# A change to a kernel

A Trainium2 kernel in raw Bass. Each change is traced through the code before it is run; then its result is given, and at the end why.

## The inputs

From the reference program:

~~~python
kernel_name = 'mk_decoder_postln_d1_seqx_r4_3d5645'
~~~

The reference program's inputs, by name, type and shape:

~~~text
x: float32 [8, 512, 256]
ctx_768: float32 [8, 512, 192]
L0_attn_Wq: float32 [256, 512]
L0_attn_Wk: float32 [256, 512]
L0_attn_Wv: float32 [256, 512]
L0_attn_Wo: float32 [512, 256]
L0_attn_bo: float32 [256]
L0_xattn_Wq: float32 [256, 256]
L0_xattn_Wk: float32 [192, 256]
L0_xattn_Wv: float32 [192, 256]
L0_xattn_Wo: float32 [256, 256]
L0_xattn_bo: float32 [256]
L0_ffn_U1: float32 [256, 64]
L0_ffn_V1: float32 [64, 1024]
L0_ffn_b1: float32 [1024]
L0_ffn_U2: float32 [1024, 64]
L0_ffn_V2: float32 [64, 256]
L0_ffn_b2: float32 [256]
~~~

## The kernel

This version passes the check below. Parts that the changes do not touch are left out, as marked.

~~~python
from contextlib import ExitStack
import concourse.bass as bass
from concourse import mybir
F32 = mybir.dt.float32
BF16 = mybir.dt.bfloat16
ALU = mybir.AluOpType
ACT = mybir.ActivationFunctionType
AX = mybir.AxisListType
P = 128
EPS = 1e-5
GELU_CUBIC = 0.044715
GELU_SCALE = 0.7978845608028654
STAGE1_AT = {
    1: [("cT", 0), ("cT", 1)],
    2: [("kX", 0), ("kX", 1)],
    3: [("vX", 0), ("vX", 1)],
    4: [("xT", 0), ("xT", 1)],
    5: [("k", 0), ("q", 0)],
    6: [("k", 1), ("q", 1)],
    7: [("k", 2), ("qT", 0)],
    8: [("k", 3), ("q", 2)],
    9: [("ek", 0), ("qT", 1)],
# ... lines 23 to 30 left out
}
Q_SUM_AT = {("q", 1): 0, ("qT", 0): 1, ("qT", 1): 2, ("qT", 2): 3}
STAGE2_AT = {
    1: ("oT", 0), 2: ("oT", 1), 3: ("y", 0), 4: ("y", 1), 6: ("x2T", 0), 7: ("x2T", 1), 8: ("f1", 0),
    9: ("f2", 0), 10: ("f2", 1), 11: ("f2", 2), 12: ("f2", 3), 13: ("f3", 0),
    14: ("f2", 4), 15: ("f2", 5), 16: ("f2", 6), 17: ("f2", 7), 18: ("f3", 1), 19: ("f4", 0), 20: ("f4", 1),
}
SLOTS = 22
EXP_LAG = 6
class Batch:
    def __init__(self, off, loop=None):
        self.off, self.loop = off, loop
    def shifted(self, by):
        return Batch(self.off + by, self.loop)
    @property
    def parity(self):
        return self.off % 2
    @property
    def first(self):
        return self.loop is None and self.off == 0
    def index(self):
        return self.off if self.loop is None else self.loop * 2 + self.off
    def count(self, per_batch, more):
        if self.loop is None:
            return self.off * per_batch + more
        return self.loop * (2 * per_batch) + (self.off * per_batch + more)
class Ring:
    def __init__(self, order, banks, full, free):
        self.place = {name: (n % len(banks), n // len(banks)) for n, name in enumerate(order)}
        self.uses = [len(order[i::len(banks)]) for i in range(len(banks))]
        self.banks, self.full, self.free = banks, full, free
    def bank(self, name):
        return self.banks[self.place[name][0]]
    def sem_full(self, name):
        return self.full[self.place[name][0]]
    def sem_free(self, name):
        return self.free[self.place[name][0]]
    def fills(self, name, batch):
        i, k = self.place[name]
        return batch.count(self.uses[i], k + 1)
    def frees(self, name, batch):
        i, k = self.place[name]
        return batch.count(self.uses[i], k + 1)
    def reads(self, name, batch):
        i, k = self.place[name]
        return batch.count(self.uses[i], k + 2)
# ... lines 77 to 85 left out
def decoder_layer(nc, x, ctx_768, a_wq, a_wk, a_wv, a_wo, a_bo, c_wq, c_wk, c_wv, c_wo, c_bo,
                  u1, v1, b1, u2, v2, b2, out):
    B, N, D = x.shape
    M, CD = ctx_768.shape[1:]
    HID = a_wq.shape[1]
    DH = 64
    HEADS, HD = 16, D // 16
    R, F = v1.shape
    T = N // P
    C = D // P
    J = HID // P
    GR = HEADS // 4
    NF = F // P
    UNITS = GR * T
    PARTS = 3 * HD
    PROD = 6 * HD
# ... lines 102 to 105 left out
    q_parts = nc.dram_tensor("q_parts", [HEADS, PARTS, N], BF16, kind="Internal").ap()
    k_parts = nc.dram_tensor("k_parts", [HEADS, PARTS, M], BF16, kind="Internal").ap()
    es = ExitStack()
    with es:
        def sb(name, shape, dt=F32):
            return es.enter_context(nc.sbuf_tensor(name, shape, dt))
        def sem(name):
            return es.enter_context(nc.semaphore(name))
        def sems(name, n):
            return [sem(f"{name}{i}") for i in range(n)]
# ... lines 116 to 132 left out
        G = sb("G", [P, J, D])
# ... lines 134 to 136 left out
        x1 = sb("x1", [P, T, D])
        st1, mv1, sd1, rs1 = sb("st1", [P, T, 6]), sb("mv1", [P, T, 2]), sb("sd1", [P, T]), sb("rs1", [P, T])
        part = sb("part", [P, 2, 3, N], BF16)
        rest = sb("rest", [P, 2, N])
        x1b = sb("x1b", [P, 2, T, D])
        vX = sb("vX", [P, 2, T, HEADS, HD + 1])
        QS = sb("QS", [P, HEADS, N], BF16)
        KS = sb("KS", [P, HEADS, M], BF16)
        mx = sb("mx", [P, GR, 4, T])
        mpart = sb("mpart", [4 * T, 2, 3, P], BF16)
        mrest = sb("mrest", [4 * T, 2, P])
# ... lines 148 to 151 left out
        oT = sb("oT", [P, C, N])
        x2 = sb("x2", [P, T, D])
        x2T = sb("x2T", [P, C, N])
        st2, mv2, sd2, rs2 = sb("st2", [P, T, 6]), sb("mv2", [P, T, 2]), sb("sd2", [P, T]), sb("rs2", [P, T])
# ... lines 156 to 158 left out
        r2 = sb("r2", [2 * R, N])
        def banks(name, n):
            return [es.enter_context(nc.psum_tensor(f"{name}{i}", [P, 512], F32)) for i in range(n)]
        order1 = [name for s in sorted(STAGE1_AT) for name in STAGE1_AT[s]]
        order2 = [STAGE2_AT[s] for s in sorted(STAGE2_AT)]
        order_max = []
        for s in range(4 * GR + 1):
            order_max += [("s", s, i) for i in range(4)] if s < 4 * GR else []
            order_max += [("m", s // 4 - 1)] if s % 4 == 0 and s else []
        order_exp = [("e", u, i) for u in range(UNITS) for i in range(4)]
        ring1 = Ring(order1, banks("ps_one", 2), sems("one_full", 2), sems("one_read", 2))
        ring2 = Ring(order2, banks("ps_two", 1), sems("two_full", 1), sems("two_read", 1))
        ring_max = Ring(order_max, banks("ps_max", 2), sems("max_full", 2), sems("max_read", 2))
        ring_exp = Ring(order_exp, banks("ps_exp", 2), sems("exp_full", 2), sems("exp_read", 2))
# ... lines 173 to 175 left out
        sp_alone, pool_alone, dve_alone, pe_alone = (sem(n) for n in ("sp_alone", "pool_alone", "dve_alone", "pe_alone"))
        x_loaded, c_loaded, stored = sem("x_loaded"), sem("c_loaded"), sem("stored")
        parts_written = sems("parts_written", 2)
# ... lines 179 to 184 left out
        stat1, mean1, sd1_ready, rs1_ready, x1_ready, x1b_ready = (sem(n) for n in (
            "stat1", "mean1", "sd1_ready", "rs1_ready", "x1_ready", "x1b_ready"))
        hi_ready, mid_ready, lo_ready = sem("hi_ready"), sem("mid_ready"), sem("lo_ready")
        mhi_ready, mrest_ready, mmid_ready, mlo_ready = (sem(n) for n in (
            "mhi_ready", "mrest_ready", "mmid_ready", "mlo_ready"))
# ... lines 190 to 192 left out
        stat2, mean2, sd2_ready, rs2_ready, x2_ready = (sem(n) for n in (
            "stat2", "mean2", "sd2_ready", "rs2_ready", "x2_ready"))
        hu_ready, hv_ready, tanh_ready, h_ready = sem("hu_ready"), sem("hv_ready"), sem("tanh_ready"), sem("h_ready")
        N_WEIGHTS = 16
        def unit_group(u):
            return u // T, u % T
        block = es.enter_context(nc.Block())
        def run(engine, slot):
            for s in range(SLOTS):
                slot(s, None, Batch(0), None)
            for s in range(SLOTS):
                slot(s, Batch(0), Batch(1), None)
            with engine.Fori(0, (B - 2) // 2) as i:
                for off in (1, 2):
                    b = Batch(off, i)
                    for s in range(SLOTS):
                        slot(s, b, b.shifted(1), b.shifted(-1))
            for s in range(SLOTS):
                slot(s, Batch(B - 1), None, Batch(B - 2))
            for s in range(SLOTS):
                slot(s, None, None, Batch(B - 1))
        @block.sync
        def _(sp):
# ... lines 216 to 229 left out
                sp.dma_start(v2_s[half * R:(half + 1) * R, :], v2).then_inc(w_loaded, 16)
            sp.dma_start(b1_s[:], b1.rearrange("(p f) -> p f", p=P)).then_inc(w_loaded, 16)
            def stack_in(g, b):
                for c in range(2):
                    if g // 2 == c:
                        sp.wait_ge(parts_written[c], b.count(96, 96))
                        sp.sem_inc(sp_alone, 1)
                hs = slice(4 * g, 4 * g + 4)
                for dst, src, first in ((QS, q_parts, 0), (KS, k_parts, 1)):
                    for row, rows in ((0, 3), (3, 2), (5, 1)):
                        at = (3 - rows) * HD if first else 0
                        sp.dma_start(dst[row * HD:(row + rows) * HD, hs, :],
                                     src[hs, at:at + rows * HD, :].rearrange("h r n -> r h n")).then_inc(stack_loaded[g], 16)
            def parts_out(c, which, b):
                k = 2 * which + c
                sp.wait_ge(lo_ready, b.count(4, k + 1))
                sp.sem_inc(sp_alone, 1)
                if which == 0:
                    for g in range(GR):
                        if not b.first:
                            sp.wait_ge(stack_loaded[g], b.count(96, 0))
                            sp.sem_inc(sp_alone, 1)
                dst = (k_parts, q_parts)[which]
                for i in range(3):
                    at = (i if which else 2 - i) * HD
                    sp.dma_start(dst[8 * c:8 * c + 8, at:at + HD, :], part[:, c, i, :]).then_inc(parts_written[c], 16)
            def slot(s, bx, b1_, b2_):
                if b1_ is not None and s == 0:
                    if not b1_.first:
                        sp.wait_ge(ring1.sem_full(("cT", 1)), ring1.fills(("cT", 1), b1_.shifted(-1)))
                        sp.sem_inc(sp_alone, 1)
                    sp.dma_start(c_s[:], c_v[b1_.index()]).then_inc(c_loaded, 16)
                    if not b1_.first:
                        sp.wait_ge(ring1.sem_full(("xTk", 0)), ring1.fills(("xTk", 0), b1_.shifted(-1)))
                        sp.sem_inc(sp_alone, 1)
                    if not b1_.first:
                        sp.wait_ge(ring1.sem_full(("xTk", 1)), ring1.fills(("xTk", 1), b1_.shifted(-1)))
                        sp.sem_inc(sp_alone, 1)
                    if not b1_.first:
                        sp.wait_ge(resid_ready, b1_.count(1, 0))
                        sp.sem_inc(sp_alone, 1)
                    sp.dma_start(x_s[:], x_v[b1_.index()]).then_inc(x_loaded, 16)
                if b1_ is not None:
                    names = STAGE1_AT.get(s, [])
                    for name in names:
                        if name in (("kX", 0), ("kX", 1)):
                            parts_out(name[1], 0, b1_)
                        if name in (("qX", 0), ("qX", 1)):
                            parts_out(name[1], 1, b1_)
                if bx is not None and s % 4 == 0 and s >= 4 and s // 4 - 1 < GR:
                    g = s // 4 - 1
                    sp.wait_ge(mlo_ready, bx.count(GR, g + 1))
                    sp.sem_inc(sp_alone, 1)
                    for i in range(3):
                        sp.dma_start(QS[PROD + i:PROD + i + 1, 4 * g:4 * g + 4, :].rearrange("a h (t n) -> a (h t) n", n=P),
                                     mpart[:, g % 2, i, :]).then_inc(maxrow_loaded[g], 16)
                if b2_ is not None and s == 20:
                    sp.wait_ge(x2_ready, b2_.count(8, 8))
                    sp.sem_inc(sp_alone, 1)
                    sp.dma_start(out_v[b2_.index()], x2[:]).then_inc(stored, 16)
                if b1_ is not None and s == SLOTS - 1:
                    for g in range(GR):
                        if bx is not None:
                            sp.wait_ge(ring_exp.sem_full(("e", 4 * g + 3, 2)), ring_exp.fills(("e", 4 * g + 3, 2), bx))
                            sp.sem_inc(sp_alone, 1)
                            sp.wait_ge(ring_exp.sem_full(("e", 4 * g + 3, 3)), ring_exp.fills(("e", 4 * g + 3, 3), bx))
                            sp.sem_inc(sp_alone, 1)
                        stack_in(g, b1_)
            run(sp, slot)
            sp.wait_ge(stored, 16 * (B + 1))
        @block.tensor
        def _(pe):
# ... lines 302 to 304 left out
            def mm(dst, lhsT, rhs, start, stop, **kw):
                return nc.tensor.matmul(dst, lhsT, rhs, start=start, stop=stop, **kw)
            def transpose(dst, src):
                return nc.tensor.transpose(dst, src, ident[0:src.shape[0], 0:src.shape[0]])
            def tile(t):
                return slice(t * P, (t + 1) * P)
# ... lines 311 to 408 left out
            def scores_for_max(s, i, b):
                g, t = unit_group(s)
                name, head = ("s", s, i), 4 * g + i
                if i == 0 and t == 0:
                    pe.wait_ge(stack_loaded[g], b.count(96, 96))
                pe.wait_ge(ring_max.sem_free(name), ring_max.frees(name, b))
                mm(ring_max.bank(name)[:], QS[0:PROD, head, tile(t)], KS[0:PROD, head, :], True, True)\
                    .then_inc(ring_max.sem_full(name), 1)
            def turn_max(g, b):
                name = ("m", g)
                for read, count in ring_max.all_read([("s", 4 * g + 3, 2), ("s", 4 * g + 3, 3)], b, then=name):
                    pe.wait_ge(read, count)
                transpose(ring_max.bank(name)[0:4 * T, 0:P], mx[:, g, :, :].rearrange("p h t -> p (h t)"))\
                    .then_inc(ring_max.sem_full(name), 1)
            def scores_for_exp(u, i, b):
                g, mc = unit_group(u)
                name, head = ("e", u, i), 4 * g + i
                if i == 0 and mc == 0:
                    pe.wait_ge(maxrow_loaded[g], b.count(48, 48))
                pe.wait_ge(ring_exp.sem_free(name), ring_exp.frees(name, b))
                mm(ring_exp.bank(name)[:], KS[0:PROD + 3, head, tile(mc)], QS[0:PROD + 3, head, :], True, True)\
                    .then_inc(ring_exp.sem_full(name), 1)
            def probs_times_v(u, b):
                g, mc = unit_group(u)
                if mc == 0:
                    if g or not b.first:
                        pe.wait_ge(o_ready, b.count(GR, g))
                    if g == 0:
                        for read, count in ring1.all_read([("vX", 0), ("vX", 1)], b):
                            pe.wait_ge(read, count)
                for read, count in ring_exp.all_read([("e", u, i) for i in range(4)], b):
                    pe.wait_ge(read, count)
                for i in range(4):
                    last = mm(ps_av[32 * i:32 * i + HD + 1, :], vX[:, b.parity, mc, 4 * g + i, :],
                              probs[:, 4 * (u % 2) + i, :], mc == 0, mc == T - 1, tile_position=(0, 32 * i))
                last.then_inc(av_done, 1)
            def turn_o(g, b):
                pe.wait_ge(o_copied, b.count(GR, g + 1))
                for t in range(T):
                    last = transpose(ps_av[:, tile(t)], oTs[:, tile(t)])
                last.then_inc(o_turned, 1)
            def slot(s, bx, b1_, b2_):
                ones = STAGE1_AT.get(s, []) if b1_ is not None else []
                u = s - EXP_LAG
                for i in range(2):
                    if bx is not None and s < UNITS:
                        scores_for_max(s, i, bx)
                if bx is not None and s >= EXP_LAG + 5 and (s - EXP_LAG - 5) % 4 == 0:
                    turn_o((s - EXP_LAG - 5) // 4, bx)
                if b2_ is not None and s == 0:
                    probs_times_v(UNITS - 1, b2_)
                for name in ones[:1]:
                    stage1(name, b1_)
                for i in range(2, 4):
                    if bx is not None and s < UNITS:
                        scores_for_max(s, i, bx)
                if bx is not None and s % 4 == 0 and 4 <= s <= UNITS:
                    turn_max(s // 4 - 1, bx)
                for i in range(2):
                    if bx is not None and 0 <= u < UNITS:
                        scores_for_exp(u, i, bx)
                if b2_ is not None and s == 0:
                    turn_o(GR - 1, b2_)
                for name in ones[1:]:
                    stage1(name, b1_)
                for i in range(2, 4):
                    if bx is not None and 0 <= u < UNITS:
                        scores_for_exp(u, i, bx)
                if b2_ is not None and s in STAGE2_AT:
                    stage2(STAGE2_AT[s], b2_)
                if bx is not None and 1 <= u <= UNITS - 1:
                    probs_times_v(u - 1, bx)
            run(pe, slot)
        @block.scalar
        def _(act):
            def stage1(name, b):
                kind, k = name
                ps = ring1.bank(name)
# ... lines 487 to 521 left out
            def exp_q(t, b):
                act.wait_ge(ring1.sem_free(("q", t)), ring1.reads(("q", t), b))
                nc.scalar.activation(qw[:, t % 2, :], qw[:, t % 2, :], ACT.Exp).then_inc(qexp_ready, 1)
            def stage2(name, b):
                kind, k = name
                ps = ring2.bank(name)
                if kind in ("y", "f4") or name == ("f3", 1):
                    return
                act.wait_ge(ring2.sem_full(name), ring2.fills(name, b))
                free = ring2.sem_free(name)
                if kind in ("oT", "x2T"):
                    dst = oT if kind == "oT" else x2T
                    nc.scalar.activation(dst[:, k, :], ps[:], ACT.Copy).then_inc(free, 1)
                if kind == "f1":
                    nc.scalar.activation(pT[:], ps[0:R, :], ACT.Copy).then_inc(free, 1)
                if kind == "f2":
                    if k >= 2:
                        act.wait_ge(h_ready, b.count(NF, k - 1))
                    nc.scalar.activation(hu[:, k % 2, :], ps[:], ACT.Identity, bias=b1_s[:, k:k + 1]).then_inc(hu_ready, 1)
                    nc.scalar.activation(hv[:, k % 2, :], ps[:], ACT.Square, bias=b1_s[:, k:k + 1]).then_inc(free, 1)
                if kind == "f3":
                    nc.scalar.activation(r2[:], ps[:], ACT.Copy, scale=0.5).then_inc(free, 1)
            def stage2_late(name, b):
                kind, k = name
                if kind == "f2":
                    act.wait_ge(hv_ready, b.count(NF, k + 1))
                    nc.scalar.activation(hv[:, k % 2, :], hv[:, k % 2, :], ACT.Tanh, scale=GELU_SCALE * GELU_CUBIC)\
                        .then_inc(tanh_ready, 1)
            def exp_scores(u, i, b):
                name = ("e", u, i)
                if u >= 2 or not b.first:
                    act.wait_ge(av_done, b.count(UNITS, u - 1))
                act.wait_ge(ring_exp.sem_full(name), ring_exp.fills(name, b))
                nc.scalar.activation(probs[:, 4 * (u % 2) + i, :], ring_exp.bank(name)[:], ACT.Exp)\
                    .then_inc(ring_exp.sem_free(name), 1)
            def copy_o(g, b):
                act.wait_ge(av_done, b.count(UNITS, 4 * (g + 1)))
                nc.scalar.activation(oTs[:], ps_av[:], ACT.Copy).then_inc(o_copied, 1)
            act.wait_ge(w_loaded, 16 * N_WEIGHTS)
            act.wait_ge(init_ready, 1)
            def slot(s, bx, b1_, b2_):
                ones = STAGE1_AT.get(s, []) if b1_ is not None else []
                u = s - EXP_LAG
                if bx is not None and s >= EXP_LAG + 5 and (s - EXP_LAG - 5) % 4 == 0:
                    copy_o((s - EXP_LAG - 5) // 4, bx)
                if b2_ is not None and s == 0:
                    copy_o(GR - 1, b2_)
                for name in ones[:1]:
                    stage1(name, b1_)
                for i in range(2):
                    if bx is not None and 0 <= u < UNITS:
                        exp_scores(u, i, bx)
                for name in ones[1:]:
                    stage1(name, b1_)
                for i in range(2, 4):
                    if bx is not None and 0 <= u < UNITS:
                        exp_scores(u, i, bx)
                for kind, k in ones:
                    if kind == "q":
                        exp_q(k, b1_)
                if b2_ is not None and s in STAGE2_AT:
                    stage2(STAGE2_AT[s], b2_)
                    stage2_late(STAGE2_AT[s], b2_)
            run(act, slot)
        @block.vector
        def _(dve):
# ... lines 588 to 597 left out
            def layernorm_stats(z, st, mv, k, s_stat, s_mean, b, per, base):
                for i in range(2):
                    t = 2 * k + i
                    nc.vector.bn_stats(out=st[:, t, :], in_=z[:, t, :]).then_inc(s_stat, 1)
                for i in range(2):
                    t = 2 * k + i
                    dve.wait_ge(s_stat, b.count(per, base + t + 1))
                    dve.sem_inc(dve_alone, 1)
                    nc.vector.bn_aggr(out=mv[:, t, :], in_=st[:, t, :]).then_inc(s_mean, 1)
            def normalise(z, mv, rs, s_done):
                for t in range(T):
                    nc.vector.tensor_scalar(z[:, t, :], z[:, t, :], mv[:, t, 0:1], rs[:, t:t + 1], ALU.subtract, ALU.mult)\
                        .then_inc(s_done, 1)
            def stage1(name, b):
# ... lines 612 to 638 left out
                if kind == "o":
                    dve.wait_ge(ring1.sem_full(name), ring1.fills(name, b))
                    dve.wait_ge(resid_ready, b.count(1, 1))
                    z = x1[:, 2 * k:2 * k + 2, :]
                    nc.vector.tensor_tensor(z, ps[:].rearrange("p (t d) -> p t d", d=D), z, ALU.add)\
                        .then_inc(ring1.sem_free(name), 1)
                    dve.wait_ge(ring1.sem_free(name), ring1.reads(name, b))
                    layernorm_stats(x1, st1, mv1, k, stat1, mean1, b, T, 0)
                    if k == 1:
                        dve.wait_ge(rs1_ready, b.count(1, 1))
                        normalise(x1, mv1, rs1, x1_ready)
                if kind in ("kX", "qX"):
                    n = k + (2 if kind == "qX" else 0)
                    dve.wait_ge(hi_ready, b.count(4, n + 1))
                    if n >= 2 or not b.first:
                        dve.wait_ge(lo_ready, b.count(4, n - 1))
                    nc.vector.scalar_tensor_tensor(rest[:, k, :], ps[:], HD ** -0.5 if kind == "qX" else 1.0, part[:, k, 0, :],
                                                   ALU.mult, ALU.subtract).then_inc(ring1.sem_free(name), 1)
# ... lines 657 to 664 left out
            def stage2(name, b):
                kind, k = name
                ps = ring2.bank(name)
                if kind in ("y", "f4"):
                    dve.wait_ge(ring2.sem_full(name), ring2.fills(name, b))
                    z = x2[:, 2 * k:2 * k + 2, :]
                    if kind == "y":
                        dve.wait_ge(stored, b.count(16, 16))
                        other = x1b[:, b.parity, 2 * k:2 * k + 2, :]
                        dve.wait_ge(x1b_ready, b.count(1, 1))
                    else:
                        other = z
                        dve.wait_ge(resid2_ready, b.count(1, 1))
                    nc.vector.tensor_tensor(z, ps[:].rearrange("p (t d) -> p t d", d=D), other, ALU.add)\
                        .then_inc(ring2.sem_free(name), 1)
                    dve.wait_ge(ring2.sem_free(name), ring2.reads(name, b))
                    base = 0 if kind == "y" else T
                    layernorm_stats(x2, st2, mv2, k, stat2, mean2, b, 2 * T, base)
                    if k == 1:
                        dve.wait_ge(rs2_ready, b.count(2, 1 + base // T))
                        normalise(x2, mv2, rs2, x2_ready)
                if kind == "f2":
                    dve.wait_ge(ring2.sem_free(name), ring2.reads(name, b))
                    dve.wait_ge(hu_ready, b.count(NF, k + 1))
                    nc.vector.scalar_tensor_tensor(hv[:, k % 2, :], hv[:, k % 2, :], 1.0 / GELU_CUBIC, hu[:, k % 2, :],
                                                   ALU.add, ALU.mult).then_inc(hv_ready, 1)
                if name == ("f3", 1):
                    dve.wait_ge(ring2.sem_full(name), ring2.fills(name, b))
                    dve.wait_ge(ring2.sem_free(("f3", 0)), ring2.reads(("f3", 0), b))
                    nc.vector.scalar_tensor_tensor(r2[:], ps[:], 0.5, r2[:], ALU.mult, ALU.add).then_inc(ring2.sem_free(name), 1)
            def stage2_late(name, b):
                kind, k = name
                if kind == "f2":
                    dve.wait_ge(tanh_ready, b.count(NF, k + 1))
                    if k >= 4:
                        dve.wait_ge(ring2.sem_full(("f3", 0)), ring2.fills(("f3", 0), b))
                    nc.vector.scalar_tensor_tensor(h[:, k % 4, :], hv[:, k % 2, :], 1.0, hu[:, k % 2, :], ALU.add, ALU.mult)\
                        .then_inc(h_ready, 1)
            def max_scores(s, i, b):
                g, t = unit_group(s)
                name = ("s", s, i)
                dve.wait_ge(ring_max.sem_full(name), ring_max.fills(name, b))
                nc.vector.tensor_reduce(mx[:, g, i, t:t + 1], ring_max.bank(name)[:], axis=AX.X, op=ALU.max)\
                    .then_inc(ring_max.sem_free(name), 1)
            def split_max(g, b):
                name = ("m", g)
                ps = ring_max.bank(name)[0:4 * T, 0:P]
                dve.wait_ge(ring_max.sem_full(name), ring_max.fills(name, b))
                if g >= 2:
                    dve.wait_ge(maxrow_loaded[g - 2], b.count(48, 48))
                else:
                    if not b.first:
                        dve.wait_ge(maxrow_loaded[g + 2], b.count(48, 0))
                nc.vector.tensor_scalar(mpart[:, g % 2, 0, :], ps, -1.0, None, ALU.mult).then_inc(mhi_ready, 1)
                dve.wait_ge(mhi_ready, b.count(GR, g + 1))
                nc.vector.scalar_tensor_tensor(mrest[:, g % 2, :], ps, -1.0, mpart[:, g % 2, 0, :], ALU.mult, ALU.subtract)\
                    .then_inc(ring_max.sem_free(name), 1)
            def divide_o(g, b):
                dve.wait_ge(o_turned, b.count(GR, g + 1))
                ps = ps_av[:].rearrange("p (t i d) -> p t i d", t=T, i=4)
                nc.vector.reciprocal(orec[:].unsqueeze(3), ps[:, :, :, HD:HD + 1]).then_inc(orec_ready, 1)
                dve.wait_ge(orec_ready, b.count(GR, g + 1))
                if g == 0:
                    for c in range(C):
                        if not b.first:
                            dve.wait_ge(ring2.sem_full(("oT", c)), ring2.fills(("oT", c), b.shifted(-1)))
                nc.vector.tensor_tensor(oN[:, :, 64 * g:64 * (g + 1)].rearrange("p t (i d) -> p t i d", i=4),
                                        ps[:, :, :, 0:HD], orec[:].unsqueeze(3).broadcast_to([P, T, 4, HD]), ALU.mult)\
                    .then_inc(o_ready, 1)
            def slot(s, bx, b1_, b2_):
                ones = STAGE1_AT.get(s, []) if b1_ is not None else []
                for i in range(2):
                    if bx is not None and s < UNITS:
                        max_scores(s, i, bx)
                if bx is not None and s >= EXP_LAG + 5 and (s - EXP_LAG - 5) % 4 == 0:
                    divide_o((s - EXP_LAG - 5) // 4, bx)
                for name in ones[:1]:
                    stage1(name, b1_)
                for i in range(2, 4):
                    if bx is not None and s < UNITS:
                        max_scores(s, i, bx)
                if bx is not None and s % 4 == 0 and 4 <= s <= UNITS:
                    split_max(s // 4 - 1, bx)
                if b2_ is not None and s == 0:
                    divide_o(GR - 1, b2_)
                for name in ones[1:]:
                    stage1(name, b1_)
                if b2_ is not None and s in STAGE2_AT:
                    stage2(STAGE2_AT[s], b2_)
                    stage2_late(STAGE2_AT[s], b2_)
            run(dve, slot)
        @block.gpsimd
        def _(pool):
            nc.gpsimd.memset(ident[:], 0.0).then_inc(const_ready, 1)
            pool.wait_ge(const_ready, 1)
            nc.gpsimd.affine_select(out=ident[:], in_=ident[:], compare_op=ALU.not_equal, fill=1.0, base=0,
# ... lines 761 to 765 left out
            def add_row(dst, src, row, s_done):
                return nc.gpsimd.tensor_tensor(dst, src, row[:].unsqueeze(1).broadcast_to([P, T, D]), ALU.add).then_inc(s_done, 1)
# ... lines 768 to 774 left out
            def stage1(name, b):
                kind, k = name
                if name == ("xT", 0):
                    pool.wait_ge(x_loaded, b.count(16, 16))
                    pool.sem_inc(pool_alone, 1)
                    if not b.first:
                        pool.wait_ge(x1b_ready, b.count(1, 0))
                        pool.sem_inc(pool_alone, 1)
                    for c in range(C):
                        if not b.first:
                            pool.wait_ge(ring1.sem_full(("x1T", c)), ring1.fills(("x1T", c), b.shifted(-1)))
                            pool.sem_inc(pool_alone, 1)
                    add_row(x1[:], x_s[:], bo_a, resid_ready)
                if kind in ("kX", "qX"):
                    n = k + (2 if kind == "qX" else 0)
                    pool.wait_ge(ring1.sem_free(name), ring1.reads(name, b))
                    pool.sem_inc(pool_alone, 1)
                    nc.gpsimd.tensor_copy(part[:, k, 1, :], rest[:, k, :]).then_inc(mid_ready, 1)
                    pool.wait_ge(mid_ready, b.count(4, n + 1))
                    pool.sem_inc(pool_alone, 1)
                    nc.gpsimd.tensor_tensor(part[:, k, 2, :], rest[:, k, :], part[:, k, 1, :], ALU.subtract).then_inc(lo_ready, 1)
                if name == ("o", 1):
                    rsqrt(mv1, sd1, rs1, mean1, sd1_ready, rs1_ready, b, 1, 1)
                if name == ("x1T", 0):
                    pool.wait_ge(x1_ready, b.count(T, T))
                    pool.sem_inc(pool_alone, 1)
                    if b.off >= 2:
                        pool.wait_ge(ring2.sem_free(("y", 1)), ring2.reads(("y", 1), b.shifted(-2)))
                        pool.sem_inc(pool_alone, 1)
                    add_row(x1b[:, b.parity, :, :], x1[:], bo_c, x1b_ready)
            def scale_q(t, b):
                pool.wait_ge(qrec_ready, b.count(T, t + 1))
                pool.sem_inc(pool_alone, 1)
                w = qw[:, t % 2, :].rearrange("p (h d) -> p h d", d=DH)
                nc.gpsimd.tensor_tensor(w, w, qrec[:, t % 2, :].unsqueeze(2).broadcast_to([P, HID // DH, DH]), ALU.mult)\
                    .then_inc(qn_ready, 1)
            def split_max(g, b):
                pool.wait_ge(ring_max.sem_free(("m", g)), ring_max.reads(("m", g), b))
                pool.sem_inc(pool_alone, 1)
                nc.gpsimd.tensor_copy(mpart[:, g % 2, 1, :], mrest[:, g % 2, :]).then_inc(mmid_ready, 1)
                pool.wait_ge(mmid_ready, b.count(GR, g + 1))
                pool.sem_inc(pool_alone, 1)
                nc.gpsimd.tensor_tensor(mpart[:, g % 2, 2, :], mrest[:, g % 2, :], mpart[:, g % 2, 1, :], ALU.subtract)\
                    .then_inc(mlo_ready, 1)
            def stage2(name, b):
                if name == ("y", 1):
                    rsqrt(mv2, sd2, rs2, mean2, sd2_ready, rs2_ready, b, 2, 1)
                if name == ("f4", 1):
                    rsqrt(mv2, sd2, rs2, mean2, sd2_ready, rs2_ready, b, 2, 2)
                if name == ("x2T", 1):
                    for c in range(C):
                        pool.wait_ge(ring2.sem_full(("x2T", c)), ring2.fills(("x2T", c), b))
                        pool.sem_inc(pool_alone, 1)
                    pool.wait_ge(x2_ready, b.count(2 * T, T))
                    pool.sem_inc(pool_alone, 1)
                    add_row(x2[:], x2[:], b2_s, resid2_ready)
            def slot(s, bx, b1_, b2_):
                ones = STAGE1_AT.get(s, []) if b1_ is not None else []
                for name in ones[:1]:
                    stage1(name, b1_)
                    if name in Q_SUM_AT:
                        scale_q(Q_SUM_AT[name], b1_)
                if bx is not None and s % 4 == 0 and 4 <= s <= UNITS:
                    split_max(s // 4 - 1, bx)
                for name in ones[1:]:
                    stage1(name, b1_)
                    if name in Q_SUM_AT:
                        scale_q(Q_SUM_AT[name], b1_)
                if b2_ is not None and s in STAGE2_AT:
                    stage2(STAGE2_AT[s], b2_)
            run(pool, slot)
_INS = ["x", "ctx_768", "L0_attn_Wq", "L0_attn_Wk", "L0_attn_Wv", "L0_attn_Wo", "L0_attn_bo", "L0_xattn_Wq", "L0_xattn_Wk",
        "L0_xattn_Wv", "L0_xattn_Wo", "L0_xattn_bo", "L0_ffn_U1", "L0_ffn_V1", "L0_ffn_b1", "L0_ffn_U2", "L0_ffn_V2", "L0_ffn_b2"]
def kernel(**inputs):
# ... lines 849 to 853 left out
    for name in _INS:
        a = np.ascontiguousarray(inputs[name])
        arrays[f"in_{name}"] = a
        args.append(nc.dram_tensor(f"in_{name}", a.shape, mybir.dt.from_np(a.dtype), kind="ExternalInput").ap())
    out = nc.dram_tensor("out_0", inputs["x"].shape, F32, kind="ExternalOutput").ap()
# ... lines 859 to 862 left out
~~~

## The check

Each version is built for the chip and then run in the instruction-level simulator with its race detector on. The run must end, and the outputs must be finite and agree with the reference within bounds. A version can fail by a data race, a semaphore race, a deadlock, NaN or inf, wrong values, a read of memory that it has not written, or a refusal by the build. The simulator fills memory that was never written with NaN and refuses most reads of bytes that still belong to an earlier tile.

## Change 1, to the kernel above

~~~diff
--- before.py
+++ after.py
@@ -31,12 +31,15 @@
 }
 Q_SUM_AT = {("q", 1): 0, ("qT", 0): 1, ("qT", 1): 2, ("qT", 2): 3}
 STAGE2_AT = {
-    1: ("oT", 0), 2: ("oT", 1), 3: ("y", 0), 4: ("y", 1), 6: ("x2T", 0), 7: ("x2T", 1), 8: ("f1", 0),
-    9: ("f2", 0), 10: ("f2", 1), 11: ("f2", 2), 12: ("f2", 3), 13: ("f3", 0),
-    14: ("f2", 4), 15: ("f2", 5), 16: ("f2", 6), 17: ("f2", 7), 18: ("f3", 1), 19: ("f4", 0), 20: ("f4", 1),
+    1: [("oT", 0), ("oT", 1)], 2: [("y", 0)], 3: [("y", 1)], 5: [("x2T", 0)], 6: [("x2T", 1)], 7: [("f1", 0)],
+    8: [("f2", 0)], 9: [("f2", 1)], 10: [("f2", 2)], 11: [("f2", 3)], 12: [("f2", 4)],
+    13: [("f3", 0), ("f2", 5)], 14: [("f2", 6)], 15: [("f2", 7)], 17: [("f3", 1)], 18: [("f4", 0)], 19: [("f4", 1)],
 }
+NORM1_AT, NORM2_AT, NORM3_AT = 16, 4, 20
 SLOTS = 22
+MAX_LAG = 1
 EXP_LAG = 6
+TURN_LAG = EXP_LAG + 5
 class Batch:
     def __init__(self, off, loop=None):
         self.off, self.loop = off, loop
@@ -160,11 +163,12 @@
         def banks(name, n):
             return [es.enter_context(nc.psum_tensor(f"{name}{i}", [P, 512], F32)) for i in range(n)]
         order1 = [name for s in sorted(STAGE1_AT) for name in STAGE1_AT[s]]
-        order2 = [STAGE2_AT[s] for s in sorted(STAGE2_AT)]
+        order2 = [name for s in sorted(STAGE2_AT) for name in STAGE2_AT[s]]
         order_max = []
-        for s in range(4 * GR + 1):
-            order_max += [("s", s, i) for i in range(4)] if s < 4 * GR else []
-            order_max += [("m", s // 4 - 1)] if s % 4 == 0 and s else []
+        for u in range(4 * GR + 1):
+            for i in range(4):
+                order_max += [("s", u, i)] if u < 4 * GR else []
+                order_max += [("m", u // 4 - 1)] if u % 4 == 0 and u and i == 1 else []
         order_exp = [("e", u, i) for u in range(UNITS) for i in range(4)]
         ring1 = Ring(order1, banks("ps_one", 2), sems("one_full", 2), sems("one_read", 2))
         ring2 = Ring(order2, banks("ps_two", 1), sems("two_full", 1), sems("two_read", 1))
@@ -230,9 +234,12 @@
                 sp.dma_start(v2_s[half * R:(half + 1) * R, :], v2).then_inc(w_loaded, 16)
             sp.dma_start(b1_s[:], b1.rearrange("(p f) -> p f", p=P)).then_inc(w_loaded, 16)
             def stack_in(g, b):
-                for c in range(2):
-                    if g // 2 == c:
-                        sp.wait_ge(parts_written[c], b.count(96, 96))
+                sp.wait_ge(parts_written[g // 2], b.count(96, 96))
+                sp.sem_inc(sp_alone, 1)
+                if not b.first:
+                    for i in (2, 3):
+                        name = ("e", 4 * g + 3, i)
+                        sp.wait_ge(ring_exp.sem_full(name), ring_exp.fills(name, b.shifted(-1)))
                         sp.sem_inc(sp_alone, 1)
                 hs = slice(4 * g, 4 * g + 4)
                 for dst, src, first in ((QS, q_parts, 0), (KS, k_parts, 1)):
@@ -262,39 +269,30 @@
                     if not b1_.first:
                         sp.wait_ge(ring1.sem_full(("xTk", 0)), ring1.fills(("xTk", 0), b1_.shifted(-1)))
                         sp.sem_inc(sp_alone, 1)
-                    if not b1_.first:
                         sp.wait_ge(ring1.sem_full(("xTk", 1)), ring1.fills(("xTk", 1), b1_.shifted(-1)))
                         sp.sem_inc(sp_alone, 1)
-                    if not b1_.first:
                         sp.wait_ge(resid_ready, b1_.count(1, 0))
                         sp.sem_inc(sp_alone, 1)
                     sp.dma_start(x_s[:], x_v[b1_.index()]).then_inc(x_loaded, 16)
+                if bx is not None and 0 <= s < GR - 1:
+                    stack_in(s + 1, bx)
                 if b1_ is not None:
-                    names = STAGE1_AT.get(s, [])
-                    for name in names:
-                        if name in (("kX", 0), ("kX", 1)):
-                            parts_out(name[1], 0, b1_)
-                        if name in (("qX", 0), ("qX", 1)):
-                            parts_out(name[1], 1, b1_)
-                if bx is not None and s % 4 == 0 and s >= 4 and s // 4 - 1 < GR:
-                    g = s // 4 - 1
+                    for kind, c in STAGE1_AT.get(s, []):
+                        if kind in ("kX", "qX"):
+                            parts_out(c, 0 if kind == "kX" else 1, b1_)
+                g, rest_of = divmod(s - MAX_LAG - 4, 4)
+                if bx is not None and rest_of == 0 and 0 <= g < GR:
                     sp.wait_ge(mlo_ready, bx.count(GR, g + 1))
                     sp.sem_inc(sp_alone, 1)
                     for i in range(3):
                         sp.dma_start(QS[PROD + i:PROD + i + 1, 4 * g:4 * g + 4, :].rearrange("a h (t n) -> a (h t) n", n=P),
                                      mpart[:, g % 2, i, :]).then_inc(maxrow_loaded[g], 16)
-                if b2_ is not None and s == 20:
+                if b2_ is not None and s == NORM3_AT:
                     sp.wait_ge(x2_ready, b2_.count(8, 8))
                     sp.sem_inc(sp_alone, 1)
                     sp.dma_start(out_v[b2_.index()], x2[:]).then_inc(stored, 16)
                 if b1_ is not None and s == SLOTS - 1:
-                    for g in range(GR):
-                        if bx is not None:
-                            sp.wait_ge(ring_exp.sem_full(("e", 4 * g + 3, 2)), ring_exp.fills(("e", 4 * g + 3, 2), bx))
-                            sp.sem_inc(sp_alone, 1)
-                            sp.wait_ge(ring_exp.sem_full(("e", 4 * g + 3, 3)), ring_exp.fills(("e", 4 * g + 3, 3), bx))
-                            sp.sem_inc(sp_alone, 1)
-                        stack_in(g, b1_)
+                    stack_in(0, b1_)
             run(sp, slot)
             sp.wait_ge(stored, 16 * (B + 1))
         @block.tensor
@@ -449,35 +447,32 @@
                 last.then_inc(o_turned, 1)
             def slot(s, bx, b1_, b2_):
                 ones = STAGE1_AT.get(s, []) if b1_ is not None else []
-                u = s - EXP_LAG
-                for i in range(2):
-                    if bx is not None and s < UNITS:
-                        scores_for_max(s, i, bx)
-                if bx is not None and s >= EXP_LAG + 5 and (s - EXP_LAG - 5) % 4 == 0:
-                    turn_o((s - EXP_LAG - 5) // 4, bx)
+                twos = STAGE2_AT.get(s, []) if b2_ is not None else []
+                um, ue = s - MAX_LAG, s - EXP_LAG
                 if b2_ is not None and s == 0:
                     probs_times_v(UNITS - 1, b2_)
-                for name in ones[:1]:
-                    stage1(name, b1_)
-                for i in range(2, 4):
-                    if bx is not None and s < UNITS:
-                        scores_for_max(s, i, bx)
-                if bx is not None and s % 4 == 0 and 4 <= s <= UNITS:
-                    turn_max(s // 4 - 1, bx)
-                for i in range(2):
-                    if bx is not None and 0 <= u < UNITS:
-                        scores_for_exp(u, i, bx)
-                if b2_ is not None and s == 0:
-                    turn_o(GR - 1, b2_)
-                for name in ones[1:]:
-                    stage1(name, b1_)
-                for i in range(2, 4):
-                    if bx is not None and 0 <= u < UNITS:
-                        scores_for_exp(u, i, bx)
-                if b2_ is not None and s in STAGE2_AT:
-                    stage2(STAGE2_AT[s], b2_)
-                if bx is not None and 1 <= u <= UNITS - 1:
-                    probs_times_v(u - 1, bx)
+                for i in range(4):
+                    if bx is not None and 0 <= um < UNITS:
+                        scores_for_max(um, i, bx)
+                    if bx is not None and 0 <= ue < UNITS:
+                        scores_for_exp(ue, i, bx)
+                    if i == 0:
+                        for name in ones[:1]:
+                            stage1(name, b1_)
+                    if i == 1:
+                        if bx is not None and um % 4 == 0 and 4 <= um <= UNITS:
+                            turn_max(um // 4 - 1, bx)
+                        if bx is not None and s >= TURN_LAG and (s - TURN_LAG) % 4 == 0:
+                            turn_o((s - TURN_LAG) // 4, bx)
+                        if b2_ is not None and s == 0:
+                            turn_o(GR - 1, b2_)
+                        for name in ones[1:]:
+                            stage1(name, b1_)
+                    if i == 2:
+                        for name in twos:
+                            stage2(name, b2_)
+                if bx is not None and 1 <= ue <= UNITS - 1:
+                    probs_times_v(ue - 1, bx)
             run(pe, slot)
         @block.scalar
         def _(act):
@@ -541,7 +536,7 @@
                     nc.scalar.activation(hv[:, k % 2, :], ps[:], ACT.Square, bias=b1_s[:, k:k + 1]).then_inc(free, 1)
                 if kind == "f3":
                     nc.scalar.activation(r2[:], ps[:], ACT.Copy, scale=0.5).then_inc(free, 1)
-            def stage2_late(name, b):
+            def tanh_h(name, b):
                 kind, k = name
                 if kind == "f2":
                     act.wait_ge(hv_ready, b.count(NF, k + 1))
@@ -561,27 +556,29 @@
             act.wait_ge(init_ready, 1)
             def slot(s, bx, b1_, b2_):
                 ones = STAGE1_AT.get(s, []) if b1_ is not None else []
-                u = s - EXP_LAG
-                if bx is not None and s >= EXP_LAG + 5 and (s - EXP_LAG - 5) % 4 == 0:
-                    copy_o((s - EXP_LAG - 5) // 4, bx)
+                twos = STAGE2_AT.get(s, []) if b2_ is not None else []
+                ue = s - EXP_LAG
+                if bx is not None and s >= TURN_LAG and (s - TURN_LAG) % 4 == 0:
+                    copy_o((s - TURN_LAG) // 4, bx)
                 if b2_ is not None and s == 0:
                     copy_o(GR - 1, b2_)
-                for name in ones[:1]:
-                    stage1(name, b1_)
-                for i in range(2):
-                    if bx is not None and 0 <= u < UNITS:
-                        exp_scores(u, i, bx)
-                for name in ones[1:]:
-                    stage1(name, b1_)
-                for i in range(2, 4):
-                    if bx is not None and 0 <= u < UNITS:
-                        exp_scores(u, i, bx)
+                for i in range(4):
+                    if bx is not None and 0 <= ue < UNITS:
+                        exp_scores(ue, i, bx)
+                    if i == 1:
+                        for name in ones[:1]:
+                            stage1(name, b1_)
+                        if b2_ is not None:
+                            for name in STAGE2_AT.get(s - 1, []):
+                                tanh_h(name, b2_)
+                    if i == 2:
+                        for name in ones[1:]:
+                            stage1(name, b1_)
                 for kind, k in ones:
                     if kind == "q":
                         exp_q(k, b1_)
-                if b2_ is not None and s in STAGE2_AT:
-                    stage2(STAGE2_AT[s], b2_)
-                    stage2_late(STAGE2_AT[s], b2_)
+                for name in twos:
+                    stage2(name, b2_)
             run(act, slot)
         @block.vector
         def _(dve):
@@ -644,9 +641,6 @@
                         .then_inc(ring1.sem_free(name), 1)
                     dve.wait_ge(ring1.sem_free(name), ring1.reads(name, b))
                     layernorm_stats(x1, st1, mv1, k, stat1, mean1, b, T, 0)
-                    if k == 1:
-                        dve.wait_ge(rs1_ready, b.count(1, 1))
-                        normalise(x1, mv1, rs1, x1_ready)
                 if kind in ("kX", "qX"):
                     n = k + (2 if kind == "qX" else 0)
                     dve.wait_ge(hi_ready, b.count(4, n + 1))
@@ -680,19 +674,18 @@
                     dve.wait_ge(ring2.sem_free(name), ring2.reads(name, b))
                     base = 0 if kind == "y" else T
                     layernorm_stats(x2, st2, mv2, k, stat2, mean2, b, 2 * T, base)
-                    if k == 1:
-                        dve.wait_ge(rs2_ready, b.count(2, 1 + base // T))
-                        normalise(x2, mv2, rs2, x2_ready)
+                if name == ("f3", 1):
+                    dve.wait_ge(ring2.sem_full(name), ring2.fills(name, b))
+                    dve.wait_ge(ring2.sem_free(("f3", 0)), ring2.reads(("f3", 0), b))
+                    nc.vector.scalar_tensor_tensor(r2[:], ps[:], 0.5, r2[:], ALU.mult, ALU.add).then_inc(ring2.sem_free(name), 1)
+            def gelu_argument(name, b):
+                kind, k = name
                 if kind == "f2":
                     dve.wait_ge(ring2.sem_free(name), ring2.reads(name, b))
                     dve.wait_ge(hu_ready, b.count(NF, k + 1))
                     nc.vector.scalar_tensor_tensor(hv[:, k % 2, :], hv[:, k % 2, :], 1.0 / GELU_CUBIC, hu[:, k % 2, :],
                                                    ALU.add, ALU.mult).then_inc(hv_ready, 1)
-                if name == ("f3", 1):
-                    dve.wait_ge(ring2.sem_full(name), ring2.fills(name, b))
-                    dve.wait_ge(ring2.sem_free(("f3", 0)), ring2.reads(("f3", 0), b))
-                    nc.vector.scalar_tensor_tensor(r2[:], ps[:], 0.5, r2[:], ALU.mult, ALU.add).then_inc(ring2.sem_free(name), 1)
-            def stage2_late(name, b):
+            def gelu_product(name, b):
                 kind, k = name
                 if kind == "f2":
                     dve.wait_ge(tanh_ready, b.count(NF, k + 1))
@@ -733,25 +726,37 @@
                     .then_inc(o_ready, 1)
             def slot(s, bx, b1_, b2_):
                 ones = STAGE1_AT.get(s, []) if b1_ is not None else []
-                for i in range(2):
-                    if bx is not None and s < UNITS:
-                        max_scores(s, i, bx)
-                if bx is not None and s >= EXP_LAG + 5 and (s - EXP_LAG - 5) % 4 == 0:
-                    divide_o((s - EXP_LAG - 5) // 4, bx)
-                for name in ones[:1]:
-                    stage1(name, b1_)
-                for i in range(2, 4):
-                    if bx is not None and s < UNITS:
-                        max_scores(s, i, bx)
-                if bx is not None and s % 4 == 0 and 4 <= s <= UNITS:
-                    split_max(s // 4 - 1, bx)
-                if b2_ is not None and s == 0:
-                    divide_o(GR - 1, b2_)
-                for name in ones[1:]:
-                    stage1(name, b1_)
-                if b2_ is not None and s in STAGE2_AT:
-                    stage2(STAGE2_AT[s], b2_)
-                    stage2_late(STAGE2_AT[s], b2_)
+                twos = STAGE2_AT.get(s, []) if b2_ is not None else []
+                twos_before = STAGE2_AT.get(s - 1, []) if b2_ is not None else []
+                um = s - MAX_LAG
+                for i in range(4):
+                    if bx is not None and 0 <= um < UNITS:
+                        max_scores(um, i, bx)
+                    if i == 0:
+                        for name in twos_before:
+                            gelu_argument(name, b2_)
+                        if b1_ is not None and s == NORM1_AT:
+                            dve.wait_ge(rs1_ready, b1_.count(1, 1))
+                            normalise(x1, mv1, rs1, x1_ready)
+                        if b2_ is not None and s in (NORM2_AT, NORM3_AT):
+                            dve.wait_ge(rs2_ready, b2_.count(2, 1 if s == NORM2_AT else 2))
+                            normalise(x2, mv2, rs2, x2_ready)
+                    if i == 1:
+                        for name in ones[:1]:
+                            stage1(name, b1_)
+                        if bx is not None and um % 4 == 0 and 4 <= um <= UNITS:
+                            split_max(um // 4 - 1, bx)
+                    if i == 2:
+                        if bx is not None and s >= TURN_LAG and (s - TURN_LAG) % 4 == 0:
+                            divide_o((s - TURN_LAG) // 4, bx)
+                        if b2_ is not None and s == 0:
+                            divide_o(GR - 1, b2_)
+                        for name in ones[1:]:
+                            stage1(name, b1_)
+                for name in twos:
+                    stage2(name, b2_)
+                for name in twos_before:
+                    gelu_product(name, b2_)
             run(dve, slot)
         @block.gpsimd
         def _(pool):
@@ -789,7 +794,7 @@
                     n = k + (2 if kind == "qX" else 0)
                     pool.wait_ge(ring1.sem_free(name), ring1.reads(name, b))
                     pool.sem_inc(pool_alone, 1)
-                    nc.gpsimd.tensor_copy(part[:, k, 1, :], rest[:, k, :]).then_inc(mid_ready, 1)
+                    nc.gpsimd.tensor_scalar(part[:, k, 1, :], rest[:, k, :], 1.0, None, ALU.mult).then_inc(mid_ready, 1)
                     pool.wait_ge(mid_ready, b.count(4, n + 1))
                     pool.sem_inc(pool_alone, 1)
                     nc.gpsimd.tensor_tensor(part[:, k, 2, :], rest[:, k, :], part[:, k, 1, :], ALU.subtract).then_inc(lo_ready, 1)
@@ -811,7 +816,7 @@
             def split_max(g, b):
                 pool.wait_ge(ring_max.sem_free(("m", g)), ring_max.reads(("m", g), b))
                 pool.sem_inc(pool_alone, 1)
-                nc.gpsimd.tensor_copy(mpart[:, g % 2, 1, :], mrest[:, g % 2, :]).then_inc(mmid_ready, 1)
+                nc.gpsimd.tensor_scalar(mpart[:, g % 2, 1, :], mrest[:, g % 2, :], 1.0, None, ALU.mult).then_inc(mmid_ready, 1)
                 pool.wait_ge(mmid_ready, b.count(GR, g + 1))
                 pool.sem_inc(pool_alone, 1)
                 nc.gpsimd.tensor_tensor(mpart[:, g % 2, 2, :], mrest[:, g % 2, :], mpart[:, g % 2, 1, :], ALU.subtract)\
@@ -830,18 +835,17 @@
                     add_row(x2[:], x2[:], b2_s, resid2_ready)
             def slot(s, bx, b1_, b2_):
                 ones = STAGE1_AT.get(s, []) if b1_ is not None else []
-                for name in ones[:1]:
+                um = s - MAX_LAG
+                for n, name in enumerate(ones):
                     stage1(name, b1_)
                     if name in Q_SUM_AT:
                         scale_q(Q_SUM_AT[name], b1_)
-                if bx is not None and s % 4 == 0 and 4 <= s <= UNITS:
-                    split_max(s // 4 - 1, bx)
-                for name in ones[1:]:
-                    stage1(name, b1_)
-                    if name in Q_SUM_AT:
-                        scale_q(Q_SUM_AT[name], b1_)
-                if b2_ is not None and s in STAGE2_AT:
-                    stage2(STAGE2_AT[s], b2_)
+                    if n == 0 and bx is not None and um % 4 == 0 and 4 <= um <= UNITS:
+                        split_max(um // 4 - 1, bx)
+                if not ones and bx is not None and um % 4 == 0 and 4 <= um <= UNITS:
+                    split_max(um // 4 - 1, bx)
+                for name in STAGE2_AT.get(s, []) if b2_ is not None else []:
+                    stage2(name, b2_)
             run(pool, slot)
 _INS = ["x", "ctx_768", "L0_attn_Wq", "L0_attn_Wk", "L0_attn_Wv", "L0_attn_Wo", "L0_attn_bo", "L0_xattn_Wq", "L0_xattn_Wk",
         "L0_xattn_Wv", "L0_xattn_Wo", "L0_xattn_bo", "L0_ffn_U1", "L0_ffn_V1", "L0_ffn_b1", "L0_ffn_U2", "L0_ffn_V2", "L0_ffn_b2"]
~~~

### Trace

**Step 1. Hunks in order.**
- `STAGE2_AT` becomes lists. Slot 1 holds `oT0, oT1` and slot 13 holds `f3 0, f2 5`. `NORM*_AT`, `MAX_LAG` and `TURN_LAG` are added.
- `order2` is flattened. `order_max` places `("m", g)` after `i == 1`. `ring2` keeps `banks("ps_two", 1)`.
- sync: `stack_in` takes in the exp waits. Groups 1 to 3 move to slots 0 to 2 of `bx`, group 0 stays at slot 21. The max rows move one slot later and the store goes by `NORM3_AT` (20).
- tensor: one loop over `i`; stage 2 moves to `i == 2`, ahead of the `i == 3` scores.
- scalar: the tanh is delayed one slot and renamed; `stage2` stays at the slot's end.
- vector: normalisations move to slots 16, 4 and 20; GELU splits into `gelu_argument` and `gelu_product`, one slot later.
- gpsimd: two `tensor_copy` become `tensor_scalar` by 1.0; `split_max` follows `um`.

**Step 2. Does the order of `ring_max` match on both engines?** PE at um = 4 issues `s(4,0)`, `s(4,1)`, `m0`, `s(4,2)`, `s(4,3)`. `order_max` gives the same, with `m0` at index 18, bank 0. The length is 64 + 4 = 68, so 34 uses per bank. DVE does `max_scores(4,0)`, `(4,1)`, `split_max(0)`, then 2 and 3. At um = 16 only `m3` remains, at slot 17. Match.

**Step 3. Can the later max rows miss the exp scores?** Group 0: turn, split and DMA all sit in slot 5, and `scores_for_exp(0, 0)` waits `maxrow_loaded[0]` in slot 6. Group 3: slot 17 and slot 18. The chain PE → DVE → Pool → SP stays inside the slot and feeds only a later slot. No cycle there.

**Step 4. Is QS or KS overwritten early by the moved `stack_in`?** At slot 0, `stack_in(1, bx)` waits `parts_written[0]` at 96 per batch (3 K and 3 Q DMAs of 16), then the full semaphores for `("e", 7, 2)` and `("e", 7, 3)` of batch bx−1. Both banks are covered and PE matmuls complete in order, so the last reader of the group is past. Does the next batch overwrite `k_parts` first? `parts_out` for `kX` is at slot 2, after `stack_in(3, bx)` in SP's order, and it waits `stack_loaded[g]` for all four g. The DMA reads are therefore complete. Max-row writes come after the same exp waits on SP.

**Step 5. The attention output.** At slot 11 ACT runs `copy_o(0)`, needing `av_done` 4; `probs_times_v(3)` ran at the end of PE slot 10 (ue = 4). PE turns at `i == 1`, and DVE divides at `i == 2`, needing only `max_scores(10, 2)`, which PE issues after the turn. PE's `probs_times_v(4)` waits `o_ready` at the slot's end. This closes in the printed order.

**Step 6. GELU over two slots.** `f2 0` is in slot 8: ACT writes `hu` and `hv` at the slot's end. In slot 9 DVE `gelu_argument` runs after `max_scores(8, 0)`, ACT `tanh_h` at `i == 1`, DVE `gelu_product` last. `f2 2` on ACT in slot 10 waits `h_ready` for one product, made in slot 9. `f2 3` finishes its product in slot 12, before `f3 0` in slot 13.

**Step 7. Two names in one slot on a ring of one bank.** `self.place` gives `(n % 1, n)`, so every stage 2 name shares one bank and one free semaphore. The indices are oT0 0, oT1 1, y0 2, y1 3, x2T0 4, x2T1 5, f1 6, f2 0 to f2 4 at 7 to 11, f3 0 at 12, f2 5 at 13. For f2 5, `frees` is 14 in the first batch; for f3 0, `reads` is also 14. So f2 5 may be filled only once f3 0 has been read. PE's `stage2` body is left out, but the printed score matmuls use that `frees` wait, and overwriting this bank needs it.

Slot 1 first. PE at `i == 2` issues oT0 and then holds for its read. ACT at slot 1 has ue = −5, so no `exp_scores`; its stage 1 work precedes PE's stage 2 point, and it reaches `for name in twos`. DVE may stand at `max_scores(0, 3)`, which the oT copy does not need. Slot 1 passes.

**Step 8. Slot 13, inside the Fori, where `bx` and `b2_` are both present.** Here ue = 13 − 6 = 7.
- PE: `i = 0, 1, 2` issue `("e", 7, 0..2)`. Then `if i == 2: for name in twos: stage2(name, b2_)` issues f3 0 and holds at f2 5 for free ≥ 14. `scores_for_exp(7, 3, bx)` belongs to `i == 3`, after it.
- Who reads f3 0? Only ACT, `nc.scalar.activation(r2[:], ps[:], ACT.Copy, scale=0.5).then_inc(free, 1)`. DVE handles only `("f3", 1)`.
- ACT: its loop runs `exp_scores(7, 0)` to `exp_scores(7, 3)`, and only afterwards `for name in twos: stage2(name, b2_)`.
- `exp_scores(7, 3)` waits `ring_exp.sem_full(("e", 7, 3))` at its fill count, which the held PE matmul would supply.

Can an earlier increment satisfy it? `("e", 7, 3)` has ring index 31, so bank 1, k = 15, 16 fills in the batch. `("e", 7, 1)` gives 15. The wait falls short by exactly one.

Can either engine go round? The Trainium skill states that TensorE completes matmuls in program order, reordering only weight loads, and that ScalarE is strict FIFO. The waits are in each engine's own stream. The cycle is PE f2 5 → ACT read of f3 0 → ACT exp 7,3 → PE score 7,3 → after PE f2 5.

**Step 9. Did the old code have this?** There each slot had one stage 2 name, after all four exp scores on PE, so the previous slot's ACT read freed the bank. The packed slot 13 introduces the cycle.

**Step 10. Other places.** The Pool `tensor_scalar` calls keep SBUF operands, with `rest` or `mrest` fp32 in and `part` or `mpart` bf16 out. Normalisation at slot 4 follows y1 at slot 3, and slot 20 follows f4 1 at slot 19. Slot 16 depends on where `("o", 1)` stands, in left-out lines. Final drain slots have `bx` None when only `b2_` runs, so slot 13 would pass there; the loop meets slot 13 with both batches earlier.

**Step 11. Weighing.** No certain fault shows before slot 13 of the first loop trip. The circular wait there holds on every schedule, given the bank-free wait that the one-bank ring demands. The remaining doubt is PE's unseen `stage2`: without that wait the fault would be a race instead. The forecast is a deadlock.

Verdict before the run: it deadlocks (chance of passing: 3 in 100).

### Result

The version deadlocked.

~~~text
DeadlockException: Deadlock detected!
simulate(): machine quiescent with 11 timeline(s) still parked — deadlock:
  Core 0: PE waits for ACT, ACT waits for PE.
  The program has branches, so an instruction said to be still to come may never run.
  Core 0: PE is stuck at I-2021 (Matmult, kernel.py:304): two_read0 (Sem105) is 13 and must be >= 14. ACT I-4159 (Activation, kernel.py:529) adds 1 on each pass of its loop, and ACT is stuck in that loop at I-4486; 75 more instructions would add to it.
  Core 0: ACT is stuck at I-4486 (Activation, kernel.py:550): exp_full1 (Sem111) is 47 and must be >= 48. PE I-1615 (Matmult, kernel.py:304) adds 1 on each pass of its loop, and PE is stuck in that loop at I-2021; 95 more instructions would add to it.
  Core 0: PL is stuck at I-7669 (EventSemaphore, just before kernel.py:776): mean1 (Sem145) is 8 and must be >= 12. DVE I-6364 (BNStatsAggregate, kernel.py:603) would add 1, but comes 35 instructions after I-6299, where DVE is stuck; 7 more instructions would add to it.
  Core 0: DVE is stuck at I-6299 (TensorReduce, kernel.py:700): max_full0 (Sem106) is 61 and must be >= 62. PE I-1409 (Matmult, kernel.py:304) adds 1 on each pass of its loop, and PE is stuck in that loop at I-2021; 101 more instructions would add to it.
  Core 0: SP is stuc
~~~

## Trying a fix

Step 8 found this circular wait. PE I-2021 is f2 5, needing `two_read0` 14 against 13; ACT I-4486 is `exp_scores(7, 3)`, needing `exp_full1` 48 against 47. PE must issue score (7, 3) before the slot's second stage 2 name; slot 13's packing stays.

~~~diff
--- before.py
+++ after.py
@@ -470,6 +470,8 @@
                             stage1(name, b1_)
                     if i == 2:
-                        for name in twos:
+                        for name in twos[:1]:
                             stage2(name, b2_)
+                for name in twos[1:]:
+                    stage2(name, b2_)
                 if bx is not None and 1 <= ue <= UNITS - 1:
                     probs_times_v(ue - 1, bx)
~~~

PE now issues score (7, 3) before f2 5, so ACT can finish its four exps and read f3 0, which frees the bank. In slot 1, oT 1 moves behind the `i == 3` score in the same way. Ring order and all counts stay as they were. The risk is a second fault in slots 14 to 21 with all three batches present, which the deadlock hid; the printed waits there show no cycle or missing guard. Chance of passing: 88 in 100.

The patched version passed the check.

The run confirms that the order change removes the circular wait and that slots 14 to 21 hid no second fault under this check; the patched version was not run on a chip. The patch cures the fault and keeps slot 13's packing. It gives up only an early place for f2 5 and oT 1. Slot 1 had no cycle, so moving oT 1 is order beyond need. No other packed slot needs mending.

## Why change 1 failed

The rule comes from the code and the run: each engine's stream stops at an unmet wait, so the read that frees a bank must not stand behind a wait for work that the filling engine issues after its next fill of that bank. Before the change, PE issued one stage 2 name per slot, after that slot's four exp scores. The cycle needed both the second name in slot 13 and the move of stage 2 ahead of the `i == 3` scores: the patched version keeps the packing and passes. The Trainium skill ("TensorE: Matmul & The Clock Gate") keeps matmuls in program order and ScalarE strictly FIFO, so a chip would hang as well (not run).

The trace in hindsight. The forecast was right, with the right cause. Step 8 decided it, on step 7's count of 14.

Step 5 is false where `divide_o` is said to be "needing only `max_scores(10, 2)`": it also waits `o_turned` and `orec_ready`, and in slot 11 stands behind `gelu_argument` of f2 2 and any first stage 1 name. Its conclusion is not disturbed by the result.

Step 7 could only infer the free wait in PE's `stage2`, whose lines are left out; the message settles it, a Matmult stuck on `two_read0`. Step 9 is too wide in crediting the old release to the previous slot's ACT read: `y`, `f4` and `("f3", 1)` are read and freed by DVE. For f3 0 the reader was ACT, so its conclusion stands. Step 10 left `("o", 1)` against slot 16 open; the patched version keeps `NORM1_AT` unchanged and passed.

To carry over. When a schedule change moves two successive fills of one bank closer together, as two names in one slot do on a one-bank ring, find the reader that frees the bank between them. Check that nothing ahead of that read, in its engine's order, waits for work the filling engine issues after the second fill.
